# A change to a kernel

A Trainium2 kernel in raw Bass. Each change is traced through the code before it is run; then its result is given, and at the end why.

## The inputs

From the reference program:

~~~python
kernel_name = 'mk_xattn_ffn_d1_seqx_r2_a9c83a'
_drawn_inputs = setup_inputs
def setup_inputs(seed: int=0):
    np.random.seed(seed)
    _w = jnp.asarray
    def _rec_inputs():
        import jax
        import jax.numpy as jnp
        _rk = jax.random.key(seed)
        x = -7.109e-05 + 0.9999 * jax.random.normal(jax.random.fold_in(_rk, 1), (8, 224, 2048), jnp.float32)
        _lenS = 224 - jax.random.randint(jax.random.fold_in(_rk, 7), (8,), 0, max(1, 224 // 4) + 1, jnp.int32)
        _lenS2 = 750 - jax.random.randint(jax.random.fold_in(_rk, 8), (8,), 0, max(1, 750 // 4) + 1, jnp.int32)
        _ctx_4096P = jax.random.normal(jax.random.fold_in(_rk, 11), (8, 16, 2048), jnp.float32)
        _ctx_4096c = jax.random.dirichlet(jax.random.fold_in(_rk, 511), 0.3 * jnp.ones((16,), jnp.float32), (8, 750))
        _ctx_4096t = jnp.einsum('bsk,bkd->bsd', _ctx_4096c, _ctx_4096P)
        _ctx_4096t = _ctx_4096t * jax.lax.rsqrt(jnp.mean(jnp.square(_ctx_4096t)) + 1e-12) * 0.953939
        ctx_4096 = -0.00010331 + 0.999899 * (_ctx_4096t + 0.3 * jax.random.normal(jax.random.fold_in(_rk, 611), (8, 750, 2048), jnp.float32))
        return (x, ctx_4096)
    x, ctx_4096 = _rec_inputs()
    def _L0_xattn_setup():
        import jax, jax.numpy as jnp
        import numpy as np
        key = jax.random.key(seed)
        k1, k2 = jax.random.split(key)
        B, Lq, Lk, D = (16, 512, 1024, 2048)
        query = jax.random.normal(k1, (B, Lq, D), dtype=jnp.float32)
        key_t = jax.random.normal(k2, (B, Lk, D), dtype=jnp.float32)
        return {'query': query, 'key': key_t}
    _L0_xattn_all = _L0_xattn_setup()
    _L0_xattn_in = {k: v for k, v in _L0_xattn_all.items() if k in ()}
    del _L0_xattn_all
    def _L0_ffn_setup():
        import jax, jax.numpy as jnp
        import numpy as np
        TOP_K = 2
        SCALING = 32.0 / 64.0
        key = jax.random.key(seed)
        ks = jax.random.split(key, 6)
        Bsz, S, Din, Dout, R, E = (4, 1024, 2048, 2048, 64, 16)
        x = jax.random.normal(ks[0], (Bsz, S, Din), dtype=jnp.float32)
        base_w = jax.random.normal(ks[1], (Dout, Din), dtype=jnp.float32) * 0.02
        base_b = jax.random.normal(ks[2], (Dout,), dtype=jnp.float32) * 0.02
        A = jax.random.normal(ks[3], (R, Din), dtype=jnp.float32) * (1.0 / np.sqrt(Din))
        B = jax.random.normal(ks[4], (E, Dout, R), dtype=jnp.float32) * 0.02
        router_w = jax.random.normal(ks[5], (E, Din), dtype=jnp.float32) * 0.02
        return {'x': x, 'base_w': base_w, 'base_b': base_b, 'A': A, 'B': B, 'router_w': router_w}
    _L0_ffn_all = _L0_ffn_setup()
    _L0_ffn_in = {k: v for k, v in _L0_ffn_all.items() if k in ('base_w', 'base_b', 'A', 'B', 'router_w')}
    del _L0_ffn_all
    return {'x': x, 'ctx_4096': ctx_4096, 'L0_ffn_base_w': _L0_ffn_in['base_w'], 'L0_ffn_base_b': _L0_ffn_in['base_b'], 'L0_ffn_A': _L0_ffn_in['A'], 'L0_ffn_B': _L0_ffn_in['B'], 'L0_ffn_router_w': _L0_ffn_in['router_w']}
def setup_inputs(seed=0):
    import zlib
    import numpy as np
    out = dict(_drawn_inputs(seed))
    spreads = {}
    factors = {'L0_ffn_base_b': 5.508}
    for name, (base, spread) in spreads.items():
        noise = np.random.default_rng([zlib.crc32(name.encode()), seed]).standard_normal(out[name].shape)
        drawn = base * np.exp(spread * noise) if base else spread * noise
        out[name] = jnp.asarray(drawn.astype(out[name].dtype))
    for name, factor in factors.items():
        out[name] = (out[name] * factor).astype(out[name].dtype)
    return out
~~~

## The kernel

This version passes the check below. Parts that the changes do not touch are left out, as marked.

~~~python
from contextlib import ExitStack
import concourse.bass as bass
from concourse import mybir
ALU = mybir.AluOpType
ACT = mybir.ActivationFunctionType
AX = mybir.AxisListType
F32 = mybir.dt.float32
F32R = mybir.dt.float32r
P = 128
BANK = 512
EPS = 1e-5
TOP_EPS = 1e-6
SCALING = 0.5
STATS = 6
def as_f32(ap):
    return ap.bitcast(F32)
def at_least(eng, sem, value):
    if isinstance(value, int) and value <= 0:
        return
# ... lines 20 to 25 stand in the diff
ROUTE_AT = {6: (0, 2), 8: (2, 5), 9: (5, 8), 10: (8, 11), 12: (11, 14), 13: (14, 17), 14: (17, 20), 15: (20, ROUTE)}
def build_identity(pool, ident, sem):
    pool.memset(ident[:, :], 0.0).then_inc(sem, 1)
    pool.wait_ge(sem, 1)
    pool.affine_select(out=ident[:, :], in_=ident[:, :], compare_op=ALU.not_equal, fill=1.0, base=0,
                       pattern=[[-1, P]], channel_multiplier=1).then_inc(sem, 1)
def xattn_ffn_kernel(nc, x, ctx, W, bias, A, Bw, router, out):
    NB, LQ, D = x.shape
    LK = ctx.shape[1]
    R, E = A.shape[0], router.shape[0]
    QT = LQ // 2
    NQ = 2
    KD = D // P
    NT = -(-LK // P)
    FULL = LK // P
    REST = LK - FULL * P
    CH = D // BANK
    RE = R + E
# ... lines 44 to 46 left out
    assert LQ == NQ * QT and D == CH * BANK and RE <= P and G % P == 0
    T = NB * LQ
    TT = T // P
    KB = KG
    KW = W.shape[1] // P
    K = KB + KW
    NC = D // BANK
    OT = BANK // P
    PK = 4
    NP = K // PK
    BP = KB // PK
    RING = 3
    EP = PK * P // R
    WB = 2
    assert T % P == 0 and TT % 2 == 0 and NP % RING == 0 and K % WB == 0 and D == W.shape[0]
    x2_d = nc.dram_tensor("x2_scratch", [T, D], F32).ap()
    xT_d = nc.dram_tensor("xT_scratch", [P, KD, T], F32).ap()
    gT_d = nc.dram_tensor("gT_scratch", [P, KG, T], F32).ap()
    out = out.rearrange("b s d -> (b s) d")
    x_v = x.rearrange("b (q p) d -> b p q d", p=QT)
    x2_v = x2_d.rearrange("(b q p) d -> b p q d", q=NQ, p=QT)
    NX = KD // 4
# ... lines 69 to 81 stand in the diff
    TIMES = {"pre": 1, "first": 1, "mid": NB - 2, "last": 1, "tail": 1}
    assert all(len(jobs) % 2 == 0 for jobs in JOBS.values())
    def number(stage, b, job, kinds):
        of = {name: [j for j in jobs if j[0] in kinds] for name, jobs in JOBS.items()}
        before = 0
        for name in JOBS:
            if name == stage:
                break
            before += TIMES[name] * len(of[name])
        n = of[stage].index(job)
        if stage == "mid":
            return b * len(of["mid"]) + (before - len(of["mid"]) + n)
        return before + n
    def job_no(stage, b, name, n=0):
        return number(stage, b, (name, n), {j[0] for jobs in JOBS.values() for j in jobs})
    def act_no(stage, b, name, n=0):
        return number(stage, b, (name, n), BY_ACT)
    def slot_of(stage, name, n=0):
        return JOBS[stage].index((name, n)) % 2
    with ExitStack() as stack:
        def sb(name, shape, dt=F32, of=stack):
            return of.enter_context(nc.sbuf_tensor(name, shape, dt))
        def sem(name):
            return stack.enter_context(nc.semaphore(name))
        ident = sb("ident", [P, P])
        gated = sb("gated", [QT, NQ, G])
        gT_st = sb("gT_st", [P, KG, LQ])
        hT = sb("hT", [RE, LQ])
        hn = sb("hn", [QT, NQ, RE])
# ... lines 111 to 116 left out
        rs1 = sb("rs1", [QT, NQ])
        rs2 = sb("rs2", [QT, NQ])
        nb1 = sb("nb1", [QT, NQ])
        nb2 = sb("nb2", [QT, NQ])
        mhalf = sb("mhalf", [QT, NQ])
        nmax = sb("nmax", [QT, NQ])
# ... lines 123 to 129 left out
        with ExitStack() as first:
            ctxT_h = sb("ctxT_h", [P, CT, LK], F32R, first)
            ctxT_l = sb("ctxT_l", [P, CT, LK], F32R, first)
            prob = sb("prob", [QT, NQ, NT * P], F32, first)
            xn = sb("xn", [QT, NQ, D], F32, first)
            val_h = sb("val_h", [P, NR, BANK], F32R, first)
            val_l = sb("val_l", [P, NR, BANK], F32R, first)
            eT_h = sb("eT_h", [P, NQ, NT, QT], F32R, first)
            eT_l = sb("eT_l", [P, NQ, NT, QT], F32R, first)
            raw = sb("raw", [P, NT, D], F32, first)
            x2 = sb("x2", [QT, NQ, D], F32, first)
            nT_h = sb("nT_h", [P, KD, LQ], F32R, first)
            nT_l = sb("nT_l", [P, KD, LQ], F32R, first)
            xT_st = sb("xT_st", [P, KD, LQ], F32, first)
            ar_h = sb("ar_h", [P, KD, RE], F32R, first)
            ar_l = sb("ar_l", [P, KD, RE], F32R, first)
# ... lines 146 to 149 left out
        a_l[0] = sb("a_l0", [P, K, P], F32R)
        w_hl = sb("w_hl", [P, K, 2, BANK], F32R)
        a_h[1] = sb("a_h1", [P, K, P], F32R)
        a_l[1] = sb("a_l1", [P, K, P], F32R)
        res = sb("res", [P, 2, BANK])
# ... lines 155 to 160 stand in the diff
        consts_ready = sem("consts_ready")
        ar_loaded = sem("ar_loaded")
        raw_loaded = [sem(f"raw_loaded{c}") for c in range(CH)]
        xn_loaded = sem("xn_loaded")
        xres_loaded = sem("xres_loaded")
        filled = sem("filled")
        high_done = sem("high_done")
        drained = sem("drained")
        score_step = sem("score_step")
        scores_done = sem("scores_done")
        max_ready = sem("max_ready")
        exp_done = sem("exp_done")
# ... lines 173 to 179 left out
        stat1, aggr1, var1, rstd1, bias1 = (sem(f"ln1_{n}") for n in ("stats", "aggr", "var", "rstd", "bias"))
        stat2, aggr2, var2, rstd2, bias2 = (sem(f"ln2_{n}") for n in ("stats", "aggr", "var", "rstd", "bias"))
        ln1_done = sem("ln1_done")
        ln2_done = sem("ln2_done")
        xT_staged = sem("xT_staged")
        xT_stored = sem("xT_stored")
        gT_stored = sem("gT_stored")
# ... lines 187 to 210 left out
        def load_piece(eng, c, p):
            s = p % RING
            if p >= BP:
                cols = slice((p - BP) * PK * P, (p - BP + 1) * PK * P)
                src = W[bass.ds(c * BANK, BANK), cols].rearrange("(o p) i -> p o i", p=P)
                eng.dma_start(piece[:, s, :, :], src).then_inc(piece_loaded[s], 16)
            else:
                for o in range(OT):
                    src = Bw[p * EP:(p + 1) * EP, bass.ds(c * BANK + o * P, P), :].rearrange("e p r -> p e r")
                    dst = piece[:, s, o, :].rearrange("p (e r) -> p e r", e=EP)
                    eng.dma_start(dst, src).then_inc(piece_loaded[s], 16)
# ... lines 222 to 225 left out
        def _(sp):
            def load_raw(b, c):
                cols = slice(c * BANK, (c + 1) * BANK)
                sp.dma_start(raw[:, 0:FULL, cols],
                             ctx[b, 0:FULL * P, cols].rearrange("(t p) d -> p t d", p=P)).then_inc(raw_loaded[c], 16)
                sp.dma_start(raw[0:REST, FULL, cols], ctx[b, FULL * P:LK, cols]).then_inc(raw_loaded[c], 16)
            def one(b, stage):
                last = stage == "last"
                if not last:
                    if stage == "first":
                        sp.wait_ge(filled, job_no("pre", 0, "qT", NX - 1) + 1)
                    else:
                        sp.wait_ge(filled, job_no("mid", b, "ctxT", 0))
                    sp.dma_start(xn[:, :, :], x_v[b + 1]).then_inc(xn_loaded, 16)
                if stage != "first":
                    sp.wait_ge(filled, job_no(stage, b, "x2T", NX - 1) + 1)
                sp.dma_start(x2[:, :, :], x_v[b]).then_inc(xres_loaded, 16)
                for c in range(CH):
# ... lines 244 to 257 stand in the diff
                sp.wait_ge(xT_staged, (b + 1) * NX)
                sp.dma_start(xT_d[:, :, bass.ds(b * LQ, LQ)], xT_st[:, :, :]).then_inc(xT_stored, 16)
            def store_gT(b, drained_gT):
                sp.wait_ge(drained, drained_gT)
                sp.dma_start(gT_d[:, :, bass.ds(b * LQ, LQ)], gT_st[:, :, :]).then_inc(gT_stored, 16)
            def load_tile(c, t):
                g = c * TT + t
                at_least(sp, ag_low, g)
                sp.dma_start(a_raw[:, 0:KB, :], gT_d[:, :, bass.ds(t * P, P)]).then_inc(ag_loaded, 16)
                at_least(sp, ax_low, g)
                sp.dma_start(a_raw[:, KB:K, :], xT_d[:, :, bass.ds(t * P, P)]).then_inc(ax_loaded, 16)
            def load_res(c, t, par, half):
                at_least(sp, out_stored[par], half * 16)
                sp.dma_start(res[:, par, :], x2_d[bass.ds(t * P, P), bass.ds(c * BANK, BANK)]).then_inc(
                    res_loaded[par], 16)
            def load_bias(c):
# ... lines 274 to 282 stand in the diff
            sp.dma_start(an[0:R, :], A).then_inc(ar_loaded, 16)
            sp.dma_start(an[R:RE, :], router).then_inc(ar_loaded, 16)
            sp.wait_ge(consts_ready, 1)
            for c in range(CH):
                load_raw(0, c)
            one(0, "first")
            with sp.Fori(1, NB - 1) as b:
                one(b, "mid")
            one(NB - 1, "last")
            load_bias(0)
            sp.wait_ge(filled, job_no("tail", NB, "hid") + 1)
            load_res(0, 0, 0, 0)
            store_xT(NB - 1)
            load_tile(0, 1)
            load_res(0, 1, 1, 0)
            store_gT(NB - 1, drained_gT=job_no("tail", NB, "gT", NG - 1) + 1)
            sp.wait_ge(xT_stored, NB * 16)
            sp.wait_ge(gT_stored, NB * 16)
# ... lines 301 to 308 stand in the diff
            def take(no):
                at_least(pe, drained, no - 1)
            def scores_of(b, stage):
                job = lambda k: job_no(stage, b, "ctxT", k)
                def transpose_block(k):
                    if k % (KD // CH) == 0:
                        pe.wait_ge(raw_loaded[k // (KD // CH)], b * 32 + 32)
                    take(job(k))
                    slot = slot_of(stage, "ctxT", k)
                    for t in range(NT):
                        rows = P if t < FULL else REST
                        last = pe.transpose(work[:, slot, t * P:t * P + rows],
                                            raw[0:rows, t, k * P:(k + 1) * P], ident[0:rows, 0:rows])
                    last.then_inc(filled, 1)
                transpose_block(0)
                transpose_block(1)
# ... lines 325 to 332 stand in the diff
                        cl = ctxT_l[:, k % CT, lo:hi]
                        pe.matmul(out, qh, ch, start=(k == 0), stop=False)
                        pe.matmul(out, qh, cl, start=False, stop=False)
                        last = pe.matmul(out, ql, ch, start=False, stop=(k == KD - 1))
# ... lines 337 to 342 stand in the diff
                    last.then_inc(score_step, 1)
                for q in range(NQ):
                    for k in (KD - 2, KD - 1):
                        pe.wait_ge(drained, job(k) + 1)
                        last = products(k, q)
                    last.then_inc(scores_done, 1)
            def transpose_rows(stage, b, name, src, n):
                take(job_no(stage, b, name, n))
                slot = slot_of(stage, name, n)
                for i in range(4):
                    k = 4 * n + i
                    for q in range(NQ):
                        at = (i // 2) * BANK + (i % 2) * LQ + q * QT
# ... lines 356 to 374 stand in the diff
                pe.wait_ge(drained, job_no(stage, b, "hid") + 1)
                slot = slot_of(stage, "hN")
                for q in range(NQ):
                    last = pe.transpose(work[0:QT, slot, q * RE:(q + 1) * RE],
                                        hT[:, q * QT:(q + 1) * QT], ident[0:RE, 0:RE])
                last.then_inc(filled, 1)
            def exps_T(stage, b):
                for q in range(NQ):
                    pe.wait_ge(exp_done, b * NQ + q + 1)
                    take(job_no(stage, b, "eT", q))
                    slot = slot_of(stage, "eT", q)
                    for t in range(NT):
                        at = (t // 3) * BANK + (t % 3) * QT
                        last = pe.transpose(work[:, slot, at:at + QT],
                                            prob[:, q, t * P:(t + 1) * P], ident[0:QT, 0:QT])
                    last.then_inc(filled, 1)
            def outputs_of(stage, b):
                pe.wait_ge(drained, job_no(stage, b, "eT", NQ - 1) + 1)
                for e in range(CH * NT):
                    c, t = e // NT, e % NT
                    if stage != "first":
                        if e == HN_AT:
                            hidden_back(stage, b)
                        if e in GT_AT:
                            pe.wait_ge(gated_done, b * NQ)
                            transpose_rows(stage, b, "gT", gated, GT_AT.index(e))
                    if stage != "last" and e in QT_AT:
                        pe.wait_ge(ln1_done, b * NQ + 2 * NQ)
                        transpose_rows(stage, b, "qT", xn, QT_AT.index(e))
                    if t == 0 and c >= 2:
                        pe.wait_ge(x2_done, b * (NQ * CH) + NQ * (c - 1))
                    pe.wait_ge(val_ready, b * (CH * NT) + e + 1)
                    for q in range(NQ):
                        out = scores[0:QT, c % 2, q * BANK:(q + 1) * BANK]
                        eh, el = eT_h[:, q, t, :], eT_l[:, q, t, :]
                        vh, vl = val_h[:, e % NR, :], val_l[:, e % NR, :]
                        pe.matmul(out, eh, vh, start=(t == 0), stop=False)
                        pe.matmul(out, eh, vl, start=False, stop=False)
                        last = pe.matmul(out, el, vh, start=False, stop=(t == NT - 1))
                    last.then_inc(val_used, 1)
# ... lines 415 to 424 stand in the diff
                for n in range(NG):
                    transpose_rows("tail", NB, "gT", gated, n)
            def transpose_weights(c, k):
                p, kk = k // PK, k % PK
                if kk == 0:
                    pe.wait_ge(piece_loaded[p % RING], piece_count(c, p))
                if isinstance(c, int) and c == 0 and k < WB:
                    pe.wait_ge(x2_done, (NB - 1) * (NQ * CH) + NQ * (CH - 1))
                else:
                    pe.wait_ge(w_ready, c * K + k - WB + 1)
                for o in range(OT):
                    last = pe.transpose(wT[:, k % WB, o * P:(o + 1) * P],
                                        piece[:, p % RING, o, kk * P:(kk + 1) * P], ident[:, :])
                last.then_inc(w_filled, 1)
# ... lines 439 to 444 left out
            def block_products(g, k, par):
                if k == KB:
                    pe.wait_ge(ax_low, g + 1)
                o = acc[:, par, :]
                pe.matmul(o, a_h[par][:, k, :], w_hl[:, k, 0, :], start=(k == 0), stop=False)
                pe.matmul(o, a_h[par][:, k, :], w_hl[:, k, 1, :], start=False, stop=False)
                last = pe.matmul(o, a_l[par][:, k, :], w_hl[:, k, 0, :], start=False, stop=(k == K - 1))
                if k == K - 1:
                    last.then_inc(tile_done, 1)
            def tile(g, par):
                start_tile(g)
                for k in range(K):
                    block_products(g, k, par)
            def chunk(c, more, hooks):
                g0 = c * TT
                start_tile(g0)
                for k in range(K):
                    if k in hooks:
                        hooks[k]()
                    if k + WB < K:
                        transpose_weights(c, k + WB)
# ... lines 466 to 468 left out
                with pe.Fori(1, TT // 2 - 1) as i:
                    tile(g0 + i * 2, 0)
                    tile(g0 + i * 2 + 1, 1)
                tile(g0 + TT - 2, 0)
                start_tile(g0 + TT - 1)
                for k in range(K):
                    block_products(g0 + TT - 1, k, 1)
# ... lines 476 to 479 left out
            an = gated[0:RE, :, :].rearrange("p q g -> p (q g)")
            for n in range(2):
                for i in range(8):
                    k = 8 * n + i
                    at = (i // 4) * BANK + (i % 4) * RE
                    last = pe.transpose(work[:, n, at:at + RE], an[:, k * P:(k + 1) * P], ident[0:RE, 0:RE])
                last.then_inc(filled, 1)
            pe.wait_ge(ln1_done, NQ)
            for n in range(NX):
                transpose_rows("pre", 0, "qT", xn, n)
            one(0, "first")
            with pe.Fori(1, NB - 1) as b:
                one(b, "mid")
            one(NB - 1, "last")
            transpose_weights(0, 0)
            transpose_weights(0, 1)
            chunk(0, True, {
                X2T_AT: lambda: x2T_of("tail", NB, NB - 1, x2),
                HID_AT: lambda: hidden_of("tail", NB),
                HN_TAIL_AT: lambda: hidden_back("tail", NB),
                GT_TAIL_AT: gated_tail,
            })
            with pe.Fori(1, NC - 1) as c:
# ... lines 503 to 505 left out
        def _(act):
            def high(stage, b, name, n, out, cols, width):
                act.wait_ge(filled, job_no(stage, b, name, n) + 1)
                src = work[:, slot_of(stage, name, n), :].rearrange("p (k c) -> p k c", k=cols)[:, :, 0:width]
                act.activation(out, src, ACT.Copy).then_inc(high_done, 1)
            def ctx_high(stage, b, k):
                if k >= CT:
                    act.wait_ge(score_step, b * (KD - 2) + k - CT + 1)
                act.wait_ge(filled, job_no(stage, b, "ctxT", k) + 1)
                act.activation(ctxT_h[:, k % CT, :], work[:, slot_of(stage, "ctxT", k), 0:LK],
                               ACT.Copy).then_inc(high_done, 1)
            def four_blocks(tile, n):
                return tile[:, 4 * n:4 * n + 4, :].rearrange("p (k i) c -> p k (i c)", k=2)
            def normalise(out, tile, q, rstd, bias, sem_done):
                act.activation(out[:, q, :], tile[:, q, :], ACT.Identity, bias=bias[:, q:q + 1],
                               scale=rstd[:, q:q + 1]).then_inc(sem_done, 1)
            def value_high(b, e):
                at_least(act, val_used, b * (CH * NT) + e - NR + 1)
                c, t = e // NT, e % NT
                act.activation(val_h[:, e % NR, :], raw[:, t, c * BANK:(c + 1) * BANK],
# ... lines 526 to 532 stand in the diff
                act.activation(t16[1][:, :, :], t16[0][:, :, :], ACT.Exp).then_inc(rexp_done, 1)
            def one(b, stage):
                for k in range(KD):
                    ctx_high(stage, b, k)
                    if stage != "first" and k in (7, 9):
                        if k == 7:
# ... lines 539 to 558 stand in the diff
                    for p in range(RING):
# ... lines 560 to 565 stand in the diff
                        n = QT_AT.index(e - 3)
                        if stage == "mid" and n == 0:
                            act.wait_ge(xT_staged, b * NX)
                        high(stage, b, "qT", n, four_blocks(nT_h, n), 2, 2 * LQ)
            def weight_high(c, k, after_next):
                act.wait_ge(w_filled, c * K + k + 1)
                act.activation(w_hl[:, k, 0, :], wT[:, k % WB, :], ACT.Copy).then_inc(w_high, 1)
# ... lines 573 to 578 left out
            def split_g(g, par):
                act.wait_ge(ag_loaded, g * 16 + 16)
                act.activation(a_h[par][:, 0:KB, :], a_raw[:, 0:KB, :], ACT.Copy).then_inc(ag_high, 1)
            def split_x(g, par):
                act.wait_ge(ax_loaded, g * 16 + 16)
                act.activation(a_h[par][:, KB:K, :], a_raw[:, KB:K, :], ACT.Copy).then_inc(ax_high, 1)
            def split_high(g, par):
                if not (isinstance(g, int) and g < 2):
                    act.wait_ge(tile_done, g - 1)
                split_g(g, par)
                split_x(g, par)
            def store(c, t, par):
                act.wait_ge(out_ready, c * TT + t + 1)
                act.dma_start(out[bass.ds(t * P, P), bass.ds(c * BANK, BANK)], res[:, par, :]).then_inc(
                    out_stored[par], 16)
            def store_last(c):
                store(c - 1, TT - 1, 1)
            def chunk(c, more, after_next, hooks):
                g0 = c * TT
                for k in range(K):
                    if k in hooks:
                        hooks[k]()
                    if k + WB < K:
                        weight_high(c, k + WB, more)
# ... lines 603 to 605 left out
                with act.Fori(1, TT // 2 - 1) as i:
# ... lines 607 to 610 left out
                split_high(g0 + TT - 1, 1)
                store(c, TT - 2, 0)
                if more:
                    split_high(g0 + TT, 0)
                    weight_high(c + 1, 0, after_next)
                    weight_high(c + 1, 1, after_next)
            for n in range(2):
                high("pre", 0, "arT", n, ar_h[:, 8 * n:8 * n + 8, :].rearrange("p (k i) c -> p k (i c)", k=2), 2, 4 * RE)
            act.wait_ge(bias1, 1)
            for q in range(NQ):
                normalise(xn, xn, q, rs1, nb1, ln1_done)
            for n in range(NX):
                high("pre", 0, "qT", n, four_blocks(nT_h, n), 2, 2 * LQ)
            one(0, "first")
            with act.Fori(1, NB - 1) as b:
                one(b, "mid")
            one(NB - 1, "last")
            def normalise_last():
                act.wait_ge(bias2, NB)
                act.wait_ge(x2_stored, NB * 16)
                for q in range(NQ):
                    normalise(x2, x2, q, rs2, nb2, ln2_done)
            def x2T_last():
                for n in range(NX):
                    high("tail", NB, "x2T", n, four_blocks(nT_h, n), 2, 2 * LQ)
            def over_nT():
                act.wait_ge(xT_staged, NB * NX)
            def split_1():
                act.wait_ge(xT_stored, NB * 16)
# ... lines 640 to 645 left out
            chunk(0, True, True, {4: normalise_last, X2T_AT: x2T_last, NEXT_SPLIT_AT + 1: over_nT,
                                  16: lambda: routing_exp(NB - 1), K - WB: split_1})
            with act.Fori(1, NC - 2) as c:
                chunk(c, True, True, {2: lambda: store_last(c), NEXT_SPLIT_AT: lambda: split_high(c * TT + 1, 1)})
            for c in range(NC - 2, NC):
                chunk(c, c < NC - 1, False,
                      {2: lambda: store_last(c), NEXT_SPLIT_AT: lambda: split_high(c * TT + 1, 1)})
            store(NC - 1, TT - 1, 1)
            for par in range(2):
                act.wait_ge(out_stored[par], NC * (TT // 2) * 16)
        @block.vector
        def _(dve):
            def low(stage, b, name, n, high_part, low_part, cols, width):
                dve.wait_ge(high_done, act_no(stage, b, name, n) + 1)
                src = work[:, slot_of(stage, name, n), :].rearrange("p (k c) -> p k c", k=cols)[:, :, 0:width]
                dve.tensor_tensor(low_part, src, as_f32(high_part), ALU.subtract).then_inc(drained, 1)
            def ctx_low(stage, b, k):
                dve.wait_ge(high_done, act_no(stage, b, "ctxT", k) + 1)
                dve.tensor_tensor(ctxT_l[:, k % CT, :], work[:, slot_of(stage, "ctxT", k), 0:LK],
                                  as_f32(ctxT_h[:, k % CT, :]), ALU.subtract).then_inc(drained, 1)
            def four_blocks(tile, n):
                return tile[:, 4 * n:4 * n + 4, :].rearrange("p (k i) c -> p k (i c)", k=2)
            def value_low(b, e):
                c, t = e // NT, e % NT
                dve.wait_ge(val_high, b * (CH * NT) + e + 1)
                dve.tensor_tensor(val_l[:, e % NR, :], raw[:, t, c * BANK:(c + 1) * BANK],
                                  as_f32(val_h[:, e % NR, :]), ALU.subtract).then_inc(val_ready, 1)
            def stats(tile, st, sem_stat, i):
                q, c = i // CH, i % CH
                dve.bn_stats(st[:, q, c, :], tile[:, q, c * BANK:(c + 1) * BANK]).then_inc(sem_stat, 1)
# ... lines 676 to 680 left out
                dve.tensor_scalar(ve[:, :], mv[:, :, 1], EPS, None, ALU.add).then_inc(sem_var, 1)
            def shift(mv, rs, nb, sem_rstd, sem_bias, n):
                dve.wait_ge(sem_rstd, n + 1)
                dve.scalar_tensor_tensor(nb[:, :], mv[:, :, 0], -1.0, rs[:, :], ALU.mult,
                                         ALU.mult).then_inc(sem_bias, 1)
# ... lines 686 to 692 stand in the diff
                    dve.wait_ge(exp_done, b * NQ + NQ)
                    dve.reciprocal(rinv[:, :], rsum[:, :]).then_inc(rinv_ready, 1)
                    dve.wait_ge(xres_loaded, b * 16 + 16)
                    dve.wait_ge(rinv_ready, b + 1)
                dve.wait_ge(val_used, b * (CH * NT) + (c + 1) * NT)
                for q in range(NQ):
                    cols = slice(c * BANK, (c + 1) * BANK)
                    dve.scalar_tensor_tensor(x2[:, q, cols], scores[0:QT, c % 2, q * BANK:(q + 1) * BANK],
                                             rinv[:, q:q + 1], x2[:, q, cols], ALU.mult,
# ... lines 702 to 708 stand in the diff
                                work[0:QT, slot_of(stage, "hN"), 0:NQ * RE]).then_inc(drained, 1)
            def wide(v):
                return v.unsqueeze(2).to_broadcast([QT, NQ, E])
            rank_w = rank[:, :].unsqueeze(1).to_broadcast([QT, NQ, E])
            def route_steps(stage, b, of):
                logits = hn[:, :, R:RE]
# ... lines 715 to 717 left out
                return [
                    lambda: v.reduce_max(lmax, logits, AX.X),
                    lambda: v.tensor_tensor(z, logits, wide(lmax), ALU.subtract),
                    lambda: v.reduce_sum(s, ez, AX.X),
                    lambda: v.reciprocal(rs, s),
                    lambda: v.tensor_tensor(p, ez, wide(rs), ALU.mult),
                    lambda: v.reduce_max(m1, p, AX.X),
                    lambda: v.tensor_tensor(eq1, p, wide(m1), ALU.is_equal),
                    lambda: v.tensor_tensor(key1, eq1, rank_w, ALU.mult),
                    lambda: v.reduce_max(k1, key1, AX.X),
                    lambda: v.tensor_tensor(one1, key1, wide(k1), ALU.is_equal),
                    lambda: v.scalar_tensor_tensor(p_rest, one1, -2.0, p, ALU.mult, ALU.add),
                    lambda: v.reduce_max(m2, p_rest, AX.X),
                    lambda: v.tensor_tensor(eq2, p_rest, wide(m2), ALU.is_equal),
                    lambda: v.tensor_tensor(key2, eq2, rank_w, ALU.mult),
                    lambda: v.reduce_max(k2, key2, AX.X),
# ... lines 734 to 741 left out
            def run_route(stage, b, of, lo, hi):
                steps = route_steps(stage, b, of)
                assert len(steps) == ROUTE
                for n in range(lo, hi):
                    if n == 0:
                        dve.wait_ge(drained, job_no(stage, b, "hN") + 1)
                    else:
                        dve.wait_ge(route, of * ROUTE + n)
                    if n == 2:
                        dve.wait_ge(rexp_done, of + 1)
                    steps[n]().then_inc(route, 1)
            def gated_T(stage, b, of, n):
                if n == 0:
                    at_least(dve, gT_stored, of * 16)
                dve.wait_ge(filled, job_no(stage, b, "gT", n) + 1)
                src = work[:, slot_of(stage, "gT", n), :].rearrange("p (k c) -> p k c", k=2)[:, :, 0:2 * LQ]
# ... lines 758 to 763 stand in the diff
                        if k == 0:
                            dve.wait_ge(x2_done, b * (NQ * CH))
                        stats(x2, st2, stat2, 2 * k)
                        stats(x2, st2, stat2, 2 * k + 1)
                        if k == 3:
                            dve.wait_ge(stat2, b * (NQ * CH))
                    if old and k == 4:
                        aggregate(st2, mv2, aggr2)
                        variance(mv2, ve2, aggr2, var2, b - 1)
                    if old and k == 5:
                        shift(mv2, rs2, nb2, rstd2, bias2, b - 1)
                    if new and 6 <= k < 10:
                        if k == 6:
                            dve.wait_ge(xn_loaded, b * 16 + 32)
                        stats(xn, st1, stat1, 2 * (k - 6))
                        stats(xn, st1, stat1, 2 * (k - 6) + 1)
                        if k == 9:
                            dve.wait_ge(stat1, b * (NQ * CH) + 2 * NQ * CH)
                    if new and k == 10:
                        aggregate(st1, mv1, aggr1)
                        variance(mv1, ve1, aggr1, var1, b + 1)
                    if new and k == 11:
# ... lines 786 to 795 stand in the diff
                if old:
                    hidden_out(stage, b)
                for e in range(NR, CH * NT):
                    value_low(b, e)
                    c, t = e // NT, e % NT
                    if old and e == HN_AT + 3:
                        hidden_back(stage, b)
                    if old and e in ROUTE_AT:
                        run_route(stage, b, b - 1, *ROUTE_AT[e])
                    if new and e - 3 in QT_AT:
                        n = QT_AT.index(e - 3)
                        low(stage, b, "qT", n, four_blocks(nT_h, n), four_blocks(nT_l, n), 2, 2 * LQ)
                    if old and e - 3 in GT_AT:
                        gated_T(stage, b, b - 1, GT_AT.index(e - 3))
                    if c >= 1 and t == 3:
                        residual(b, c - 1)
                        if not new:
                            dve.wait_ge(x2_done, b * (NQ * CH) + c * NQ)
                            for q in range(NQ):
                                stats(x2, st2, stat2, q * CH + c - 1)
                residual(b, CH - 1)
            def weight_low(c, k):
                dve.wait_ge(w_high, c * K + k + 1)
                dve.tensor_tensor(w_hl[:, k, 1, :], wT[:, k % WB, :], as_f32(w_hl[:, k, 0, :]),
                                  ALU.subtract).then_inc(w_ready, 1)
            def split_low(g, par):
                dve.wait_ge(ax_high, g + 1)
                dve.tensor_tensor(a_l[par][:, KB:K, :], a_raw[:, KB:K, :], as_f32(a_h[par][:, KB:K, :]),
                                  ALU.subtract).then_inc(ax_low, 1)
            def finish(g, par):
                dve.wait_ge(res_ready, g + 1)
                dve.wait_ge(tile_done, g + 1)
                dve.tensor_tensor(res[:, par, :], acc[:, par, :], res[:, par, :], ALU.add).then_inc(out_ready, 1)
            def chunk(c, more, hooks):
                g0 = c * TT
                for k in range(K):
                    if k in hooks:
                        hooks[k]()
                    if k + WB < K:
                        weight_low(c, k + WB)
# ... lines 836 to 838 left out
                with dve.Fori(1, TT // 2 - 1) as i:
# ... lines 840 to 843 left out
                split_low(g0 + TT - 1, 1)
                finish(g0 + TT - 2, 0)
                if more:
                    split_low(g0 + TT, 0)
# ... lines 848 to 850 left out
            dve.memset(prob[:, :, LK:NT * P], 0.0).then_inc(consts_ready, 1)
# ... lines 852 to 854 left out
            for i in range(NQ * CH):
                stats(xn, st1, stat1, i)
# ... lines 857 to 859 left out
            shift(mv1, rs1, nb1, rstd1, bias1, 0)
            for n in range(2):
                eight = lambda tile: tile[:, 8 * n:8 * n + 8, :].rearrange("p (k i) c -> p k (i c)", k=2)
                low("pre", 0, "arT", n, eight(ar_h), eight(ar_l), 2, 4 * RE)
            for n in range(NX):
                low("pre", 0, "qT", n, four_blocks(nT_h, n), four_blocks(nT_l, n), 2, 2 * LQ)
            dve.wait_ge(consts_ready, 2 + E)
            one(0, "first")
            with dve.Fori(1, NB - 1) as b:
                one(b, "mid")
            one(NB - 1, "last")
            def last_stats():
                dve.wait_ge(x2_done, NB * NQ * CH)
                for q in range(NQ):
                    stats(x2, st2, stat2, q * CH + CH - 1)
# ... lines 875 to 877 left out
            def x2T_last():
                for n in range(NX):
                    low("tail", NB, "x2T", n, four_blocks(nT_h, n), four_blocks(nT_l, n), 2, 2 * LQ)
# ... lines 881 to 900 left out
        def _(pool):
# ... lines 902 to 904 left out
            def stage_xT(stage, b, of):
                if not (isinstance(of, int) and of == 0):
                    at_least(pool, xT_stored, of * 16)
                for n in range(NX):
                    pool.wait_ge(drained, job_no(stage, b, "x2T", n) + 1)
# ... lines 910 to 912 left out
            def gate(of):
                pool.wait_ge(route, of * ROUTE + ROUTE)
# ... lines 915 to 923 left out
            def add_bias(c, g, par, half):
                pool.wait_ge(bias_loaded, c * 16 + 16)
                pool.wait_ge(res_loaded[par], half * 16 + 16)
                pool.tensor_tensor(res[:, par, :], res[:, par, :], bias_b[:, :], ALU.add).then_inc(res_ready, 1)
# ... lines 928 to 930 left out
            def pair(c, i):
                for par in range(2):
                    tile(c, c * TT + i * 2 + par, par, c * (TT // 2) + i)
# ... lines 934 to 977 left out
~~~

## The check

Each version is built for the chip and then run in the instruction-level simulator with its race detector on. The run must end, and the outputs must be finite and agree with the reference within bounds. A version can fail by a data race, a semaphore race, a deadlock, NaN or inf, wrong values, a read of memory that it has not written, or a refusal by the build. The simulator fills memory that was never written with NaN and refuses most reads of bytes that still belong to an earlier tile.

## Change 1, to the kernel above

~~~diff
--- before.py
+++ after.py
@@ -20,6 +20,7 @@
     eng.wait_ge(sem, value)
 ROUTE = 22
 HN_AT = 2
+LN1_AT = (4, 6)
 QT_AT = (8, 10, 12, 14)
 GT_AT = (18, 20)
 ROUTE_EXP_AT = 7
@@ -69,13 +70,16 @@
     NG = KG // 4
     def group(name, n):
         return [(name, i) for i in range(n)]
-    BEFORE = group("ctxT", KD)
+    X2T_AFTER = (KD - 3, KD - 2, KD - 1)
+    BEFORE = [j for k in range(KD) for j in [("ctxT", k)] +
+              ([("x2T", X2T_AFTER.index(k))] if k in X2T_AFTER else [])] + [("x2T", NX - 1)]
+    HID_EARLY = KD - 4
     OLD = [("hid", 0), ("hN", 0)]
     JOBS = {
         "pre": group("arT", 2) + group("qT", NX),
-        "first": BEFORE + group("eT", NQ) + group("qT", NX),
-        "mid": BEFORE + group("x2T", NX) + group("eT", NQ) + OLD + group("qT", NX) + group("gT", NG),
-        "last": BEFORE + group("x2T", NX) + group("eT", NQ) + OLD + group("gT", NG),
+        "first": group("ctxT", KD) + group("eT", NQ) + group("qT", NX),
+        "mid": BEFORE + group("eT", NQ) + OLD + group("qT", NX) + group("gT", NG),
+        "last": BEFORE + group("eT", NQ) + OLD + group("gT", NG),
         "tail": group("x2T", NX) + OLD + group("gT", NG),
     }
     BY_ACT = ("arT", "qT", "ctxT", "x2T", "eT")
@@ -155,6 +159,13 @@
         bias_b = sb("bias_b", [P, BANK])
         scores = stack.enter_context(nc.psum_tensor("scores", [P, NQ, 2 * BANK], F32))
         work = stack.enter_context(nc.psum_tensor("work", [P, 2, 2 * BANK], F32))
+        CUT = LK - 2 * P
+        S_OFF = BANK - CUT
+        all_scores = lambda q: scores[0:QT, q, S_OFF:S_OFF + LK]
+        hid_at = slice(S_OFF + LK, S_OFF + LK + LQ)
+        hid_place = lambda stage: (work[0:RE, slot_of(stage, "hid"), 0:LQ] if stage == "tail"
+                                   else scores[0:RE, 1, hid_at])
+        assert S_OFF >= 0 and S_OFF + LK + LQ <= 2 * BANK
         acc = scores[:, 1, :].rearrange("p (i c) -> p i c", i=2)
         wT = scores[:, 0, :].rearrange("p (i c) -> p i c", i=WB)
         ident_ready = sem("ident_ready")
@@ -244,14 +255,14 @@
                     if not last:
                         sp.wait_ge(val_ready, b * (CH * NT) + (c + 1) * NT)
                         load_raw(b + 1, c)
+                    if last and c == 0:
+                        sp.wait_ge(xT_stored, (NB - 2) * 16)
+                        sp.wait_ge(gT_stored, (NB - 2) * 16)
+                        load_tile(0, 0)
                     if stage != "first" and c == 0:
                         store_xT(b - 1)
                 if stage != "first":
                     store_gT(b - 1, drained_gT=job_no(stage, b, "gT", NG - 1) + 1)
-                if last:
-                    sp.wait_ge(xT_stored, (NB - 1) * 16)
-                    sp.wait_ge(gT_stored, (NB - 1) * 16)
-                    load_tile(0, 0)
                 sp.wait_ge(x2_done, (b + 1) * (NQ * CH))
                 sp.dma_start(x2_v[b], x2[:, :, :]).then_inc(x2_stored, 16)
             def store_xT(b):
@@ -274,9 +285,11 @@
                 at_least(sp, res_ready, c * TT)
                 sp.dma_start(bias_b[:, :], bias[bass.ds(c * BANK, BANK)].unsqueeze(0).to_broadcast([P, BANK])
                              ).then_inc(bias_loaded, 16)
-            def pair(c, i):
+            def pair(c, i, with_bias=False):
                 for par in range(2):
                     load_tile(c, i * 2 + par)
+                    if with_bias and par == 0:
+                        load_bias(c)
                     load_res(c, i * 2 + par, par, c * (TT // 2) + i)
             sp.dma_start(xn[:, :, :], x_v[0]).then_inc(xn_loaded, 16)
             an = gated[0:RE, :, :].rearrange("p q g -> p (q g)")
@@ -301,8 +314,8 @@
             with sp.Fori(1, TT // 2) as i:
                 pair(0, i)
             with sp.Fori(1, NC) as c:
-                load_bias(c)
-                with sp.Fori(0, TT // 2) as i:
+                pair(c, 0, with_bias=True)
+                with sp.Fori(1, TT // 2) as i:
                     pair(c, i)
         @block.tensor
         def _(pe):
@@ -325,8 +338,8 @@
                 if stage != "first":
                     pe.wait_ge(x2_done, b * (NQ * CH))
                 def products(k, q):
-                    for lo, hi in ((0, BANK), (BANK, LK)):
-                        out = scores[0:QT, q, lo:hi]
+                    for lo, hi in ((0, CUT), (CUT, LK)):
+                        out = all_scores(q)[:, lo:hi]
                         qh = nT_h[:, k, q * QT:(q + 1) * QT]
                         ql = nT_l[:, k, q * QT:(q + 1) * QT]
                         ch = ctxT_h[:, k % CT, lo:hi]
@@ -337,6 +350,8 @@
                     return last
                 for k in range(KD - 2):
                     transpose_block(k + 2)
+                    if stage != "first" and k + 2 in X2T_AFTER:
+                        x2T_of(stage, b, b - 1, x2, (X2T_AFTER.index(k + 2),))
                     pe.wait_ge(drained, job(k) + 1)
                     for q in range(NQ):
                         last = products(k, q)
@@ -356,19 +371,21 @@
                         last = pe.transpose(work[:, slot, at:at + QT],
                                             src[:, q, k * P:(k + 1) * P], ident[0:QT, 0:QT])
                 last.then_inc(filled, 1)
-            def hidden_of(stage, b):
-                take(job_no(stage, b, "hid"))
-                out = work[0:RE, slot_of(stage, "hid"), 0:LQ]
-                for k in range(KD):
+            def hidden_of(stage, b, lo=0, hi=KD):
+                if stage == "tail":
+                    take(job_no(stage, b, "hid"))
+                out = hid_place(stage)
+                for k in range(lo, hi):
                     if k % 4 == 0:
                         pe.wait_ge(drained, job_no(stage, b, "x2T", k // 4) + 1)
                     pe.matmul(out, ar_h[:, k, :], nT_h[:, k, :], start=(k == 0), stop=False)
                     pe.matmul(out, ar_h[:, k, :], nT_l[:, k, :], start=False, stop=False)
                     last = pe.matmul(out, ar_l[:, k, :], nT_h[:, k, :], start=False, stop=(k == KD - 1))
-                last.then_inc(filled, 1)
-            def x2T_of(stage, b, of, src):
+                if hi == KD:
+                    last.then_inc(filled, 1)
+            def x2T_of(stage, b, of, src, groups=range(NX)):
                 pe.wait_ge(ln2_done, (of + 1) * NQ)
-                for n in range(NX):
+                for n in groups:
                     transpose_rows(stage, b, "x2T", src, n)
             def hidden_back(stage, b):
                 take(job_no(stage, b, "hN"))
@@ -415,10 +432,11 @@
             def one(b, stage):
                 scores_of(b, stage)
                 if stage != "first":
-                    x2T_of(stage, b, b - 1, x2)
+                    x2T_of(stage, b, b - 1, x2, (NX - 1,))
+                    hidden_of(stage, b, 0, HID_EARLY)
                 exps_T(stage, b)
                 if stage != "first":
-                    hidden_of(stage, b)
+                    hidden_of(stage, b, HID_EARLY, KD)
                 outputs_of(stage, b)
             def gated_tail():
                 pe.wait_ge(gated_done, NB * NQ)
@@ -526,7 +544,7 @@
                                ACT.Copy).then_inc(val_high, 1)
             def exponentials(b, q):
                 act.wait_ge(max_ready, b * NQ + q + 1)
-                act.activation(prob[:, q, 0:LK], scores[0:QT, q, 0:LK], ACT.Exp, bias=nmax[:, q:q + 1],
+                act.activation(prob[:, q, 0:LK], all_scores(q), ACT.Exp, bias=nmax[:, q:q + 1],
                                scale=1.0, accum_out=rsum[:, q:q + 1]).then_inc(exp_done, 1)
             def routing_exp(of):
                 act.wait_ge(route, of * ROUTE + 2)
@@ -539,20 +557,15 @@
                             act.wait_ge(bias2, b)
                             act.wait_ge(x2_stored, b * 16)
                         normalise(x2, x2, (k - 7) // 2, rs2, nb2, ln2_done)
+                    if stage != "first" and k in X2T_AFTER:
+                        n = X2T_AFTER.index(k)
+                        high(stage, b, "x2T", n, four_blocks(nT_h, n), 2, 2 * LQ)
                     if k in (5, 8, 10, 11):
                         value_high(b, (5, 8, 10, 11).index(k))
-                    if stage != "last" and k in (12, 14):
-                        if k == 12:
-                            act.wait_ge(bias1, b + 2)
-                        normalise(xn, xn, (k - 12) // 2, rs1, nb1, ln1_done)
-                x2T_high = lambda n: high(stage, b, "x2T", n, four_blocks(nT_h, n), 2, 2 * LQ)
                 exponentials(b, 0)
                 if stage != "first":
-                    x2T_high(0)
+                    high(stage, b, "x2T", NX - 1, four_blocks(nT_h, NX - 1), 2, 2 * LQ)
                 exponentials(b, 1)
-                if stage != "first":
-                    for n in range(1, NX):
-                        x2T_high(n)
                 for q in range(NQ):
                     high(stage, b, "eT", q, eT_h[:, q, :, :].rearrange("p (k i) c -> p k (i c)", k=2), 2, 3 * QT)
                 if stage == "last":
@@ -560,6 +573,10 @@
                         load_piece(act, 0, p)
                 for e in range(NR, CH * NT):
                     value_high(b, e)
+                    if stage != "last" and e in LN1_AT:
+                        if e == LN1_AT[0]:
+                            act.wait_ge(bias1, b + 2)
+                        normalise(xn, xn, LN1_AT.index(e), rs1, nb1, ln1_done)
                     if stage != "first" and e == ROUTE_EXP_AT:
                         routing_exp(b - 1)
                     if stage != "last" and e - 3 in QT_AT:
@@ -686,7 +703,7 @@
             def row_max(b):
                 for q in range(NQ):
                     dve.wait_ge(scores_done, b * NQ + q + 1)
-                    dve.reduce_max(nmax[:, q:q + 1], scores[0:QT, q, 0:LK], AX.X,
+                    dve.reduce_max(nmax[:, q:q + 1], all_scores(q), AX.X,
                                    negate=True).then_inc(max_ready, 1)
             def residual(b, c):
                 if c == 0:
@@ -702,7 +719,7 @@
                                              ALU.add).then_inc(x2_done, 1)
             def hidden_out(stage, b):
                 dve.wait_ge(filled, job_no(stage, b, "hid") + 1)
-                dve.tensor_copy(hT[:, :], work[0:RE, slot_of(stage, "hid"), 0:LQ]).then_inc(drained, 1)
+                dve.tensor_copy(hT[:, :], hid_place(stage)).then_inc(drained, 1)
             def hidden_back(stage, b):
                 dve.wait_ge(filled, job_no(stage, b, "hN") + 1)
                 dve.tensor_copy(hn[:, :, :].rearrange("p q r -> p (q r)"),
@@ -758,6 +775,7 @@
                 dve.tensor_copy(four_blocks(gT_st, n), src).then_inc(drained, 1)
             def one(b, stage):
                 old, new = stage != "first", stage != "last"
+                x2T_low = lambda n: low(stage, b, "x2T", n, four_blocks(nT_h, n), four_blocks(nT_l, n), 2, 2 * LQ)
                 for k in range(KD):
                     ctx_low(stage, b, k)
                     if old and k < 4:
@@ -786,10 +804,11 @@
                         shift(mv1, rs1, nb1, rstd1, bias1, b + 1)
                     if k in (11, 12, 13, 14):
                         value_low(b, k - 11)
+                    if old and k in X2T_AFTER:
+                        x2T_low(X2T_AFTER.index(k))
                 row_max(b)
                 if old:
-                    for n in range(NX):
-                        low(stage, b, "x2T", n, four_blocks(nT_h, n), four_blocks(nT_l, n), 2, 2 * LQ)
+                    x2T_low(NX - 1)
                 for q in range(NQ):
                     three = lambda tile: tile[:, q, :, :].rearrange("p (k i) c -> p k (i c)", k=2)
                     low(stage, b, "eT", q, three(eT_h), three(eT_l), 2, 3 * QT)
~~~

### Trace

1. Hunks in order.
- `LN1_AT = (4, 6)`: new constant.
- `JOBS`: x2T 0 to 2 follow ctxT 13, 14, 15, then x2T 3. `HID_EARLY` = 12. Touches `filled`, `drained`, `high_done` and the `work` slots.
- `CUT`, `S_OFF`, `all_scores`, `hid_place`: new places in `scores`.
- SP: `load_tile(0, 0)` moves to `c == 0` of stage last with waits of `(NB - 2) * 16`. `load_bias` moves into `pair`.
- PE: `products` writes `all_scores`, x2T groups enter the k loop, `hidden_of` is split and loses `take` outside the tail.
- ACT: exp reads `all_scores`, x2T `high` enters the k loop, the `xn` normalise moves to e = 4, 6.
- DVE: `row_max`, `hidden_out`, and `x2T_low` in the k loop.

2. Numbers. LQ = 224, QT = 112, KD = 16, NX = 4, LK = 750, NT = 6, CH = 4. CUT = 494, S_OFF = 18. `all_scores(q)` is columns 18:768, cut into 18:512 and 512:768, so each matmul stays in one bank. `hid_at` is 768:992, and 992 ≤ 1024 meets the assert. `scores[:, 0]` is banks 0 and 1 of the tensor, `scores[:, 1]` banks 2 and 3. The hidden sum (RE = 80 partitions) therefore sits in bank 3, beside columns 512:768 of the q = 1 scores (112 partitions). Both use quadrants 0 to 2.

3. Job order in mid, as offsets: ctxT 0..13 = 0..13, x2T0 = 14, ctxT14 = 15, x2T1 = 16, ctxT15 = 17, x2T2 = 18, x2T3 = 19, eT = 20, 21, hid = 22, hN = 23, qT 24..27, then gT. The stage length is unchanged. PE fills in this order: `transpose_block(13)` and x2T0 at k = 11, block 14 and x2T1 at k = 12, block 15 and x2T2 at k = 13, x2T3 after the scores. ACT and DVE handle ctxT k and then the x2T group at k = 13, 14, 15, which matches. The counters agree on all three engines.

4. Does x2T `high` overwrite `nT_h` blocks that the score products still read? x2T0 writes blocks 0:4 once `filled` reaches offset 15. That transpose is issued at k = 11, after products 0..10, and the Trainium skill, PSUM — Partial Sum Buffer, states that matmuls start and complete in program order, so products 0..3 are finished. x2T1 (blocks 4:8) follows products 11. x2T2 (blocks 8:12) is issued at k = 13, after products 12. x2T3 (12:16) is issued after products 14 and 15 of both q. Each wait on `filled` covers the readers.

5. Can the interleaving deadlock? x2T0 needs `ln2_done` ≥ b·NQ, given by ACT at k = 7 and 9, which need only `filled` for ctxT 9, issued at PE k = 7. ACT x2T0 follows `ctx_high(13)`, which waits on `score_step` ≥ b·14 + 13 − CT + 1. At PE k = 12, `take(15)` needs ctxT13 drained, with 12 score steps done, so CT ≥ 2 is needed. The passing order has the same need, since block k+2 took on the drain of block k. `take(16)` needs x2T0 drained, which follows directly. `take(17)` at k = 13 needs ctxT14: step 15 − CT ≤ 13 holds. `take(18)` needs x2T1. `take(19)` needs `drained` ≥ offset 18, the drain of ctxT15. The value of CT is in lines left out; with CT ≥ 2 no cycle forms.

6. Is the early hidden sum ordered against the readers of bank 3? PE order after the loop: products 14, 15 for q = 0 with `scores_done` +1, the same for q = 1, then `x2T_of(stage, b, b - 1, x2, (NX - 1,))`, then `hidden_of(stage, b, 0, HID_EARLY)`. Its only waits are `drained` ≥ offsets 15, 17 and 19, for x2T0, x2T1, x2T2. The last of these is `x2T_low(2)`, which DVE issues at k = 15, before `row_max(b)`. So all three waits are met before `row_max` begins, and usually before the final products end.

7. The readers. `row_max` for q = 1 waits on `scores_done` ≥ b·2 + 2 and reads `all_scores(1)`, columns 18:768, which includes bank 3. `exponentials(b, 1)` waits on `max_ready` and reads the same columns on ACT. PE meanwhile issues 8 transposes of x2T3 and then 36 matmuls into columns 768:992 of bank 3. The first PE wait on `exp_done` is in `exps_T`, after these matmuls, and PE never waits on `max_ready` in the printed lines. DVE does not wait on `filled` for hid until `hidden_out`. No semaphore therefore separates PE's writes to bank 3 from the DVE and ACT reads of bank 3. The Trainium skill, PSUM — Partial Sum Buffer, states that a TensorE write together with another engine's read on one bank and quadrant is a collision even at disjoint columns. In the passing code this sum went to a `work` slot behind `take`. The fault is first reached at b = 1, stage mid, and recurs on every later batch. The missing order holds on every schedule.

8. Written-bits in bank 3. The k = 0 hidden matmul has `start=True` and clears the bits of bank 3 on quadrants 0 to 2. The score group ended earlier in PE order, and only bits are cleared, so the score data stays. Between k = 11 and k = 12 of the hidden sum, `exps_T` writes only `work`. The sum itself is correct.

9. Does `outputs_of` overwrite the hidden sum before `hidden_out`? c = 1 writes banks 2 and 3 from e = 6. `hidden_back` at e = 2 waits for `drained` ≥ hid + 1, which closes it. Against the previous batch, the `x2_done` wait before the products covers the residual reads. With `take` gone for hid, hN in slot 1 needs `drained` ≥ offset 22, which covers eT1 in that slot. qT0 in slot 0 follows the hid drain, later than eT0's.

10. `load_tile(0, 0)` reads tokens 0:128, batch 0 of `gT_d` and `xT_d`. The waits ask for 96. At that point SP has issued `store_xT` and `store_gT` for batches 0..5, six each, so 96 is the full count and batch 0 has landed. The destination `a_raw` is declared in lines left out; whether it shares bytes with a first-phase buffer still live in stage last cannot be told.

11. `load_bias(c)` still waits on `res_ready` ≥ c·TT. It now follows `load_tile(c, 0)`, which waits on `ag_low` and `ax_low` ≥ c·TT, the split of the previous chunk's last tile; that does not depend on the new bias. `add_bias` waits on `bias_loaded`.

12. The `xn` normalise at e = 4 waits on `bias1` ≥ b + 2, set by DVE at k = 11 after the stats. PE reads `xn` at e = 8 behind `ln1_done` ≥ 2b + 4, given at e = 6. `value_high(6)` needs only `val_used` for earlier e. The `x2` reload waits for x2T3's fill, after all four groups.

13. Weighing. Counters, slots and reloads close. The open item is step 7: PE writes bank 3 of `scores` while DVE's `row_max` and ACT's exp may read it, unordered from b = 1 on. The bytes are disjoint, so the finding rests on the bank rule. The `a_raw` placement is undecided and would be met only at b = 7. The forecast is a PSUM bank conflict, counted as a data race.

Verdict before the run: it fails with a data race (chance of passing: 17 in 100).

### Result

The version failed with a data race.

~~~text
PsumBankConflict: PSUM bank conflict (core 0): DVE READ(scores) and the earlier PE WRITE(scores) both use PSUM bank 3, partitions 0-31, and nothing orders them: the earlier instruction is PE instruction #856 and engine DVE is only synchronized with PE instructions through #836.
Prior Instruction I-1377 :  PE Matmult out=[dt.float32@scores_set+1792:[[2048, 80], [1, 224]]] in=[dt.float32r@nT_h_set+672:[[3584, 128], [1, 224]], dt.float32r@ar_l_set+240:[[1280, 128], [1, 80]]] start_tensor_calc=False stop_tensor_calc=False tile_size=(128, 128) tile_position=(0, 0) 
Current Instruction I-5884 : DVE TensorReduce wait:S[scores_done]>=R[DVE_tmp_5881] out=[dt.float32@nmax_set+1:[[2, 112], [1, 1]]] in=[dt.float32@scores_set+1042:[[2048, 112], [1, 750]]] op=AluOpType.max axis=AxisListType.X negate=True  update:S[max_ready]++1
~~~

## Trying a fix

Step 7 found this: the message's PE #856 is a hidden-sum matmul at `scores_set+1792` (row 1, column 768), unordered against DVE's `row_max` read of 750 columns from `+1042`. `hidden_of(stage, b, 0, HID_EARLY)` needs the q = 1 `exp_done`, which follows both engines' reads.

~~~diff
--- before.py
+++ after.py
@@ -434,4 +434,5 @@
                 if stage != "first":
                     x2T_of(stage, b, b - 1, x2, (NX - 1,))
+                    pe.wait_ge(exp_done, b * NQ + NQ)
                     hidden_of(stage, b, 0, HID_EARLY)
                 exps_T(stage, b)
~~~

`exp_done` ≥ b·NQ + 2 follows ACT's q = 1 read, which waits on `max_ready` and so follows `row_max`. No cycle forms: PE has already issued x2T3, and `row_max` and both exponentials need nothing later from PE. The count is exact, and later increments come from ACT in order. The remaining risk is the earlier `load_tile(0, 0)`, because the placement of `a_raw` is not printed. Chance of passing: 84 in 100.

The patched version passed the check.

The run confirms that the wait orders the early sum after q = 1's `row_max` and exponential, and that no deadlock follows; the patched version was not run on a chip. The patch cures the fault. It gives up the overlap of the first 12 hidden blocks with those reads, and it also holds back q = 0's eT transposes, which only write `work`. Placing wait and sum after those transposes would avoid that, untried. The `a_raw` remark guessed at left-out lines.

## Why change 1 failed

The rule comes from the Trainium skill, PSUM — Partial Sum Buffer: a TensorE write and another engine's read on one bank and quadrant collide even at disjoint columns. In the earlier kernel the sum lay in a `work` slot behind `take`, which waits for the drain of that slot's previous job, so it shared no bank with the score reads.

On a chip an overlap raises `PSUM_COLLISION` and can corrupt the row maximum (not run).

The trace in hindsight. Two statements of step 5 are false. Inside the k loop the earlier order did not have the same need of CT ≥ 2. There block k + 2 took on the drain of block k with k score steps done, and `ctx_high(k)` asks for k − CT + 1, which CT ≥ 1 meets. Step 5 also says that the ACT work at k = 7 and 9 needs only `filled`, but the `x2` normalise waits on `bias2` and `x2_stored` as well. Neither touched the verdict. Step 7 decided it, on step 2's placing of `hid_at` in bank 3 and step 6's list of waits. The ACT exp read of bank 3 was not reported, and its conflict was not run apart; the patch orders it too. The message prints no batch; b = 1 is likely. Steps 5 (the value of CT) and 10 (the place of `a_raw`) rested on left-out lines. The patched version keeps the interleaved order and the early `load_tile(0, 0)`, so the simulator finds no deadlock or race there. No second fault showed.

To carry over. When a matmul output moves into spare columns of a PSUM tensor, work out its bank and quadrants, list every VectorE and ScalarE read or write of that bank in those quadrants, and find the semaphore that orders each against the write; disjoint columns do not separate them.
